# A change to a kernel

A Trainium2 kernel in raw Bass. Each change is traced through the code before it is run; then its result is given, and at the end why.

## The inputs

The reference program's inputs, by name, type and shape:

~~~text
x: float32 [6250, 128]
src: int32 [106250]
dst: int32 [106250]
edge_attr_16: float32 [106250, 16]
edge_attr_3: float32 [106250, 3]
edge_weight: float32 [106250]
edge_weight1: float32 [106250, 1]
L0_gnn_Wq: float32 [128, 128]
L0_gnn_bq: float32 [128]
L0_gnn_Wk: float32 [128, 128]
L0_gnn_bk: float32 [128]
L0_gnn_Wv: float32 [128, 128]
L0_gnn_bv: float32 [128]
L0_gnn_We1: float32 [128, 1]
L0_gnn_be1: float32 [128]
L0_gnn_We2: float32 [8, 128]
L0_gnn_be2: float32 [8]
L0_gnn_Wo: float32 [128, 128]
L0_gnn_bo: float32 [128]
L0_gnn_ln_g: float32 [128]
L0_gnn_ln_b: float32 [128]
L1_gnn_W_l: float32 [128, 128]
L1_gnn_b_l: float32 [128]
L1_gnn_W_r: float32 [128, 128]
L1_gnn_b_r: float32 [128]
L1_gnn_att: float32 [4, 32]
L1_gnn_bias: float32 [128]
L2_gnn_W: float32 [128, 128]
L2_gnn_att_src: float32 [128]
L2_gnn_att_dst: float32 [128]
L2_gnn_bias: float32 [128]
L2_gnn_gamma: float32 [128]
L2_gnn_beta: float32 [128]
L3_gnn_Wr0: float32 [128, 128]
L3_gnn_br0: float32 [128]
L3_gnn_Ws0: float32 [128, 128]
L3_gnn_Wr1: float32 [128, 128]
L3_gnn_br1: float32 [128]
L3_gnn_Ws1: float32 [128, 128]
~~~

## The kernel

This version passes the check below. Parts that the changes do not touch are left out, as marked.

~~~python
from contextlib import ExitStack, contextmanager
import concourse.bass as bass
from concourse import mybir
P = 128
N = 6250
E = 106250
D = 128
NB = 50
NP = NB * P
G = 7
R = 126
W = G * P
T = R * G
EP = T * P
SLOTS = 3
CB = 5
NC = NB // CB
assert EP >= E + N and NP >= N + P and R % SLOTS == 0 and R % 2 == 0 and NC * CB == NB and NC % 2 == 0
H0, H1 = 8, 4
HB = 50
# ... lines 21 to 30 left out
class Stage:
    def __init__(self, nc, name, stack):
        self.nc, self.name, self.stack, self.sems = nc, name, stack, []
    def sem(self, name):
        s = self.nc.alloc_semaphore(f"{self.name}_{name}")
        self.sems.append(s)
        return s
    def sb(self, name, shape, dt=F32):
        return self.stack.enter_context(self.nc.sbuf_tensor(f"{self.name}_{name}", shape, dt))
# ... lines 40 to 44 left out
        st = Stage(nc, name, stack)
# ... lines 46 to 48 left out
class Chain:
    def __init__(self, eng, sem):
        self.eng, self.sem, self.n = eng, sem, 0
    def __call__(self, ins):
# ... lines 53 to 58 stand in the diff
def per_tile(ap, g=G):
    return ap.rearrange("p (o n) -> p o n", o=1).to_broadcast([ap.shape[0], g, ap.shape[1]])
def group(col, gi, width=1):
    return col[:, bass.ds(gi * (G * width), G * width)]
# ... lines 63 to 67 left out
        sb = lambda n, s, dt=F32: keep.enter_context(nc.sbuf_tensor(f"{name}_{n}", s, dt))
        self.other = sb("other", [P, T], I32)
# ... lines 70 to 77 left out
def constants(nc, keep):
# ... lines 79 to 81 left out
    sb = lambda n, s, dt=F32: keep.enter_context(nc.sbuf_tensor(f"const_{n}", s, dt))
    c.ident, c.ident_bf = sb("ident", [P, P]), sb("ident_bf", [P, P], BF16)
    c.lane, c.column = sb("lane", [P, 1]), sb("column", [P, P])
    c.before, c.after = sb("before", [P, P]), sb("after", [P, P])
    c.ones = sb("ones", [P, P])
    with stage(nc, "constants") as st:
        made, ones_ready, ident_ready, bf_ready = (st.sem(n) for n in ("made", "ones", "ident", "bf"))
        with nc.Block() as block:
# ... lines 90 to 107 left out
            def _(dve):
                dve.wait_ge(ident_ready, 2)
# ... lines 110 to 124 stand in the diff
        ps_counts, ps_sums = st.ps("counts", [P, 512]), st.ps("sums", [P, 512])
        loaded, steps, paid, split = (st.sem(n) for n in ("loaded", "steps", "paid", "split"))
        cleared, hot_ready, hot_used, counted, copied, summed = (
            st.sem(n) for n in ("cleared", "hot_ready", "hot_used", "counted", "copied", "summed"))
        with nc.Block() as block:
            @block.sync
            def _(sp):
                for buf, src in ((key, key_d), (other, other_d), (weight, weight_d), (real, real_d)):
                    sp.dma_start(buf[:], src).then_inc(loaded, 16)
                sp.wait_ge(loaded, 64)
            @block.scalar
            def _(act):
                act.wait_ge(loaded, 64)
# ... lines 138 to 168 stand in the diff
                link(dve.tensor_tensor(upto[:], upto[:], totals[:], ALU.subtract))
                link(dve.tensor_tensor(first[:], upto[:], ps_sums[:, 0:HB], ALU.add))
            @block.tensor
# ... lines 172 to 187 stand in the diff
        same, rank, at = st.sb("same", [P, G, P]), st.sb("rank", [P, 2, G]), st.sb("at", [P, 2, G])
        picked = st.sb("picked", [P, G, HB])
        at_i = st.sb("at_i", [P, 2, G], I32)
        pay_slot = st.sb("pay_slot", [P, 2, G, 4])
        running = st.sb("running", [P, 2, HB])
        ps_lo, ps_key = st.ps("lo", [P, 8, P]), st.ps("key", [P, 8, P])
        ps_run, ps_look = st.ps("run", [P, 512]), st.ps("look", [P, G, 64])
        (spread, keys_read, lo_t_ready, ran, snapped, looked, picked_s, look_read, ranked, placed, staged, slot_free,
         pool_go, at_ready) = (
            st.sem(n) for n in ("spread", "keys_read", "lo_t", "ran", "snapped", "looked", "picked", "look_read",
# ... lines 198 to 217 stand in the diff
                        a = lo_bf[:, col].to_broadcast([P, P])
                        b = hi_bf[:, col].to_broadcast([P, P])
                        pe.matmul(ps_lo[:, j, :], a, c.ident_bf[:], start=True, stop=True)
# ... lines 221 to 227 stand in the diff
                    for j in range(G):
                        k = (s * G + j) % 2
# ... lines 230 to 240 stand in the diff
                    for s in range(2):
                        gi = 2 * i + s
                        act.wait_ge(slot_free, gi + 1)
                        act.copy(pay_slot[:, s].rearrange("p g f -> p (g f)"),
                                 group(pay[:].rearrange("p t f -> p (t f)"), gi, 4)).then_inc(staged, 1)
                        for j in range(G):
                            k = (s * G + j) % 2
                            act.wait_ge(ran, gi * G + (j + 1))
# ... lines 249 to 269 stand in the diff
                    dve.tensor_reduce(at[:, s], picked[:], AX.X, ALU.add).then_inc(picked_s, 1)
                    dve.wait_ge(picked_s, gi + 1)
                    dve.wait_ge(slot_free, gi + 1)
                    dve.tensor_tensor(at_i[:, s], at[:, s], rank[:, s], ALU.add).then_inc(at_ready, 1)
# ... lines 274 to 280 stand in the diff
                    for s in range(2):
                        gi = 2 * i + s
                        pool.wait_ge(staged, gi + 1)
                        pool.wait_ge(at_ready, gi + 1)
                        pool.sem_inc(pool_go, 1)
                        for j in range(G):
                            pool.indirect_dma_start(
                                o.payload, bass.IndirectOffsetOnAxis(ap=at_i[:, s, j:j + 1].bitcast(U32), axis=0),
                                pay_slot[:, s, j, :], None).then_inc(scattered[s], 16)
            @block.sync
            def _(sp):
                sp.sem_inc(slot_free, 2)
                with sp.Fori(0, R // 2) as i:
                    for s in range(2):
                        sp.wait_ge(scattered[s], 16 * G * (i + 1))
                        sp.sem_inc(slot_free, 1)
    with stage(nc, f"rows_{o.name}") as st:
        rows = st.sb("rows", [R, W, 4])
        key, rel = st.sb("key", [R, W]), st.sb("rel", [R, W])
# ... lines 300 to 302 left out
        loaded, steps, based, based2, turned = (st.sem(n) for n in ("loaded", "steps", "based", "based2", "turned"))
# ... lines 304 to 360 left out
        turned, copied = st.sem("turned"), st.sem("copied")
# ... lines 362 to 391 left out
def transpose_weights(nc, c, name, pairs):
    with stage(nc, name) as st:
        ps = st.ps("turn", [P, len(pairs), 512])
        turned, copied = st.sem("turned"), st.sem("copied")
        with nc.Block() as block:
            @block.tensor
            def _(pe):
                for n, (dst, src) in enumerate(pairs):
                    k, m = src.shape
                    pe.transpose(ps[0:m, n, 0:k], src, c.ident[0:k, 0:k]).then_inc(turned, 1)
            @block.vector
            def _(dve):
                for n, (dst, src) in enumerate(pairs):
                    k, m = src.shape
                    dve.wait_ge(turned, n + 1)
                    dve.tensor_copy(dst, ps[0:m, n, 0:k]).then_inc(copied, 1)
                dve.wait_ge(copied, len(pairs))
def node_tables(nc, c, name, x, weight, bias, out_w, tables, dots=None):
    with stage(nc, name) as st:
        xs, xt, y = st.sb("xs", [P, 2, CB, D]), st.sb("xt", [P, 2, CB, D]), st.sb("y", [P, 2, CB, out_w])
        prod, dot = st.sb("prod", [P, CB, D]), st.sb("dot", [P, 2, CB])
        ps_t, ps_y = st.ps("t", [P, 8, P]), st.ps("y", [P, CB, 512])
        xs_ready, turned, xt_ready, multiplied, y_ready, dot_ready, slot_free = (
            st.sem(n) for n in ("xs_ready", "turned", "xt_ready", "multiplied", "y_ready", "dot_ready", "slot_free"))
        stored = [st.sem(f"stored{s}") for s in range(2)]
        n_st = len(tables) + (dots is not None)
# ... lines 418 to 433 stand in the diff
                        pe.wait_ge(xs_ready, n + 1)
                        for q in range(CB):
                            mm = pe.transpose(ps_t[:, q, :], xs[:, s, q, :], c.ident[:])
                        mm.then_inc(turned, 1)
                        pe.wait_ge(xt_ready, n + 1)
                        pe.wait_ge(y_ready, n + 1)
                        for q in range(CB):
                            mm = pe.matmul(ps_y[:, q, 0:out_w], xt[:, s, q, :], weight, start=True, stop=True)
                        mm.then_inc(multiplied, 1)
            @block.vector
            def _(dve):
                dve.sem_inc(y_ready, 1)
# ... lines 446 to 452 stand in the diff
                            dve.tensor_tensor(y[:, s], ps_y[:, :, 0:out_w], per_tile(bias, CB), ALU.add).then_inc(y_ready, 1)
                        if dots is not None:
                            dve.wait_ge(y_ready, n + 2)
                            dve.tensor_tensor(prod[:], y[:, s, :, 0:D], per_tile(dots[0], CB),
                                              ALU.mult).then_inc(dot_ready, 1)
                            dve.wait_ge(dot_ready, 2 * n + 1)
# ... lines 459 to 464 stand in the diff
                        sp.wait_ge(y_ready, n + 2)
                        if dots is not None:
                            sp.wait_ge(dot_ready, 2 * n + 2)
                        for table, c0, w in tables:
                            sp.dma_start(table[bass.ds(n * (CB * P), CB * P), :].rearrange("(q p) d -> p q d", p=P),
                                         y[:, s, :, c0:c0 + w]).then_inc(stored[s], 16)
                        if dots is not None:
                            with nc.allow_non_contiguous_dma(reason="one value per node"):
                                sp.dma_start(dots[1][bass.ds(n * (CB * P), CB * P), :].rearrange("(q p) o -> p (q o)", p=P),
                                             dot[:, s]).then_inc(stored[s], 16)
                    for s in range(2):
                        sp.wait_ge(stored[s], (16 * n_st) * (i + 1))
                        sp.sem_inc(slot_free, 1)
def edge_scores(nc, c, o, name, table, table_w, window, window_w, spill, spill_at, scores, heads, mode, k):
    with stage(nc, name) as st:
# ... lines 480 to 487 left out
        (idx_staged, rel_staged, spread, hot_ready, expanded, consumed, reduced, scored, spill_done, pool_go, multiplied,
         leaked) = (
            st.sem(n) for n in ("idx_staged", "rel_staged", "spread", "hot_ready", "expanded", "consumed", "reduced",
                                "scored", "spill_done", "pool_go", "multiplied", "leaked"))
        gathered, win_loaded, spilled = ([st.sem(f"{n}{s}") for s in range(SLOTS)]
                                         for n in ("gathered", "win_loaded", "spilled"))
        bias_mode = mode == "dot"
        if bias_mode:
            length = st.sb("length", [P, SLOTS, G])
            hidden = st.sb("hidden", [P, G, P])
            ps_len, ps_bias = st.ps("len", [P, 8, P]), st.ps("bias", [P, G, H0])
# ... lines 499 to 511 stand in the diff
                    gi = SLOTS * i + s
                    act.wait_ge(consumed, gi + 1)
                    act.copy(idx[:, s], group(o.other, gi)).then_inc(idx_staged, 1)
                    act.copy(rel[:, s], group(o.rel_bf, gi)).then_inc(rel_staged, 1)
                    if bias_mode:
                        act.copy(length[:, s], group(o.weight, gi)).then_inc(len_staged, 1)
                    _, base = nc.values_load_multi_w_load_instructions(
                        o.base[0:1, bass.ds(gi * 8, 8)], engines=[act.engine], min_val=0, max_val=N,
                        skip_runtime_bounds_check_because="keys are node numbers")
                    with nc.allow_non_contiguous_dma(reason="a row of one value per node"):
                        for j in range(G):
                            act.dma_start(win[:, s, j, :], window[bass.ds(base[j], P), :]).then_inc(win_loaded[s], 16)
                def hidden_layer(i, s):
                    gi = SLOTS * i + s
                    if bias_mode:
                        act.wait_ge(len_spread, gi + 1)
                        act.wait_ge(biased, gi + 1)
                        act.activation(hidden[:], ps_len[:, 0:G, :], ACT.Silu, bias=k["be1"],
# ... lines 530 to 536 stand in the diff
                    for s in range(SLOTS):
                        gi = SLOTS * i + s
                        pool.wait_ge(idx_staged, gi + 1)
                        pool.wait_ge(spill_done, gi + 1)
                        pool.sem_inc(pool_go, 1)
                        for j in range(G):
                            pool.indirect_dma_start(
                                rows[:, s, j, :], None, table,
                                bass.IndirectOffsetOnAxis(ap=idx[:, s, j:j + 1].bitcast(U32), axis=0)
                            ).then_inc(gathered[s], 16)
            @block.sync
            def _(sp):
                sp.sem_inc(spill_done, SLOTS)
# ... lines 550 to 561 left out
            def _(pe):
                def spread_columns(i, s):
# ... lines 564 to 566 left out
                    for j in range(G):
                        mm = pe.matmul(ps_rel[:, j, :], rel[:, s, j:j + 1].to_broadcast([P, P]), c.ident_bf[:],
                                       start=True, stop=True)
                    mm.then_inc(spread, 1)
                    if bias_mode:
                        pe.wait_ge(len_staged, gi + 1)
                        pe.wait_ge(hid_ready, gi + 1)
                        for j in range(G):
                            mm = pe.matmul(ps_len[:, j, :], length[:, s, j:j + 1].to_broadcast([P, P]), c.ident[:],
                                           start=True, stop=True)
                        mm.then_inc(len_spread, 1)
                def expand_windows(i, s):
                    gi = SLOTS * i + s
                    pe.wait_ge(hot_ready, gi + 2)
                    pe.wait_ge(win_loaded[s], (16 * G) * (i + 1))
                    pe.wait_ge(consumed, gi + SLOTS)
                    for j in range(G):
                        mm = pe.matmul(ps_x[:, j, 0:window_w], hot_t[:, s, j, :], win[:, s, j, :], start=True, stop=True)
                    mm.then_inc(expanded, 1)
                    if bias_mode:
                        pe.wait_ge(hid_ready, gi + 2)
                        pe.wait_ge(scored, gi + 1)
                        for j in range(G):
                            mm = pe.matmul(ps_bias[:, j, :], hidden[:, j, :], k["we2t"], start=True, stop=True)
# ... lines 591 to 597 stand in the diff
                    gi = SLOTS * i + s
                    dve.wait_ge(spread, gi + 1)
                    dve.tensor_scalar(hot_t[:, s], ps_rel[:, 0:G, :], c.lane[:, 0:1], None,
                                      ALU.is_equal).then_inc(hot_ready, 1)
                def score(i, s):
# ... lines 603 to 606 left out
                    out = scores[:, bass.ds(gi * (G * heads), G * heads)]
                    if mode == "dot":
                        dve.tensor_tensor(prod[:], ps_x[:, 0:G, :], rows[:, s, :, 0:D], ALU.mult).then_inc(consumed, 1)
                        dve.wait_ge(consumed, gi + (SLOTS + 1))
                        dve.tensor_reduce(red[:], prod[:].rearrange("p g (h d) -> p (g h) d", h=heads),
                                          AX.X, ALU.add).then_inc(reduced, 1)
# ... lines 613 to 617 left out
                    elif mode == "gat2":
                        dve.tensor_tensor(prod[:], ps_x[:, 0:G, :], rows[:, s], ALU.add).then_inc(consumed, 1)
# ... lines 620 to 622 left out
                        dve.tensor_tensor(prod[:], act_m[:], per_tile(k["att"]), ALU.mult).then_inc(multiplied, 1)
                        dve.wait_ge(multiplied, gi + 1)
                        dve.tensor_reduce(out, prod[:].rearrange("p g (h d) -> p (g h) d", h=heads),
                                          AX.X, ALU.add).then_inc(scored, 1)
                    else:
                        dve.tensor_tensor(prod[:], rows[:, s], per_tile(k["att"]), ALU.mult).then_inc(multiplied, 1)
                        dve.wait_ge(multiplied, gi + 1)
                        dve.tensor_reduce(red[:], prod[:], AX.X, ALU.add).then_inc(reduced, 1)
                        dve.wait_ge(reduced, gi + 1)
                        dve.tensor_tensor(act_m[:, 0, 0:G], ps_x[:, 0:G, 0], red[:], ALU.add).then_inc(consumed, 1)
                        dve.wait_ge(consumed, gi + (SLOTS + 1))
                        dve.scalar_tensor_tensor(out, act_m[:, 0, 0:G], 0.2, act_m[:, 0, 0:G],
                                                 ALU.mult, ALU.max).then_inc(scored, 1)
# ... lines 636 to 642 stand in the diff
        rows = st.sb("rows", [P, SLOTS, G, D])
        hot, msg = st.sb("hot", [P, SLOTS, G, P]), st.sb("msg", [P, SLOTS, G, D])
        idx = st.sb("idx", [P, SLOTS, G], I32)
        ps_sum = st.ps("sum", [P, SLOTS, 8, P])
        ready, hot_ready, summed, idx_staged, pool_go = (
            st.sem(n) for n in ("ready", "hot_ready", "summed", "idx_staged", "pool_go"))
        loaded = [st.sem(f"loaded{s}") for s in range(SLOTS)]
        per_slot = 16 * (G if spill is None else 1)
        parts = [acc, st.sb("odd", [P, NP])]
        turns = [(G + 1) // 2, G // 2]
        added = [st.sem("added_even"), st.sem("added_odd")]
        def messages(eng, i, s):
            w = alpha[:, bass.ds((SLOTS * i + s) * (G * heads), G * heads)]
            eng.tensor_tensor(msg[:, s].rearrange("p g (h d) -> p (g h) d", h=heads),
                              rows[:, s].rearrange("p g (h d) -> p (g h) d", h=heads),
                              over_tiles(w, D // heads), ALU.mult).then_inc(ready, 1)
        with nc.Block() as block:
# ... lines 660 to 699 left out
            def _(dve):
                def one_hot(i, s):
                    dve.tensor_tensor(hot[:, s], per_tile(c.column[:]), over_tiles(group(o.rel, SLOTS * i + s), P),
                                      ALU.is_equal).then_inc(hot_ready, 1)
                    if spill is None:
                        dve.wait_ge(loaded[s], per_slot * (i + 1))
                        messages(dve, i, s)
                def add(i, s):
                    gi = SLOTS * i + s
                    _, base = nc.values_load_multi_w_load_instructions(
                        o.base[0:1, bass.ds(gi * 8, 8)], engines=[dve.engine], min_val=0, max_val=N,
                        skip_runtime_bounds_check_because="keys are node numbers")
                    dve.wait_ge(summed, gi + (SLOTS + 1))
                    for j in range(G):
                        at = parts[j % 2][:, bass.ds(base[j], P)]
                        dve.wait_ge(added[j % 2], gi * turns[j % 2] + (j // 2 + 1))
                        dve.tensor_tensor(at, at, ps_sum[:, s, j, :], ALU.add).then_inc(added[j % 2], 1)
                for part, done in zip(parts, added):
# ... lines 718 to 729 stand in the diff
                dve.wait_ge(added[0], R * turns[0] + 2)
            @block.tensor
            def _(pe):
                pe.sem_inc(summed, SLOTS)
                with pe.Fori(0, R // SLOTS) as i:
                    for s in range(SLOTS):
                        gi = SLOTS * i + s
                        pe.wait_ge(hot_ready, gi + 1)
                        pe.wait_ge(ready, gi + (SLOTS + 1))
                        for j in range(G):
                            mm = pe.matmul(ps_sum[:, s, j, :], msg[:, s, j, :], hot[:, s, j, :], start=True, stop=True)
                        mm.then_inc(summed, 1)
def segment_softmax(nc, c, o, name, scores, heads, first):
    with stage(nc, name) as st:
# ... lines 744 to 752 left out
            st.sem(n) for n in ("steps", "turned", "copied", "last_ready", "row_turned", "row_ready", "col_turned",
                                "exp_in", "exp_out", "max_in", "max_t", "max_row", "max_all", "done"))
        n_carry = heads * (2 if first else 4)
        cols = scores[:].rearrange("p (r g h) -> p g h r", g=G, h=heads)
        with nc.Block() as block:
            @block.tensor
            def _(pe):
                for h in range(heads):
                    if h >= 2:
                        pe.wait_ge(copied, h - 1)
                    for t in range(G):
                        mm = pe.transpose(ps_turn[0:R, h % 2, t, :], cols[:, t, h, :], c.ident[:])
                    mm.then_inc(turned, 1)
                if first:
                    for h in range(heads):
                        pe.wait_ge(max_in, 1)
                        mm = pe.transpose(ps_col[0:1, 0:R] if h % 2 else ps_row[0:1, 0:R], col_max[:, h:h + 1],
# ... lines 770 to 825 left out
                    link(dve.tensor_scalar(neg[:], first["real"], BIG, -BIG, ALU.mult, ALU.add))
# ... lines 827 to 876 left out
        steps, turn_ready, sined = st.sem("steps"), st.sem("turn_ready"), st.sem("sined")
# ... lines 878 to 899 left out
def batch_norm_relu(nc, acc, k):
    with stage(nc, "batch_norm") as st:
        sq = st.sb("sq", [P, N])
        m, scale, ss = st.sb("m", [P, 1]), st.sb("scale", [P, 1]), st.sb("ss", [P, 1])
        steps, centred, squared, scaled, out = (st.sem(n) for n in ("steps", "centred", "squared", "scaled", "out"))
        var_ready, rooted = st.sem("var_ready"), st.sem("rooted")
        a = acc[:, 0:N]
        with nc.Block() as block:
# ... lines 908 to 923 left out
            def _(act):
# ... lines 925 to 927 left out
                act.wait_ge(var_ready, 1)
                act.activation(scale[:], m[:], ACT.Sqrt).then_inc(rooted, 1)
# ... lines 930 to 932 left out
def node_update(nc, c, name, acc, x, mode, k):
    with stage(nc, name) as st:
        at, xs, xt = (st.sb(n, [P, 2, CB, D]) for n in ("at", "xs", "xt"))
        h, y, z = st.sb("h", [P, CB, D]), st.sb("y", [P, CB, D]), st.sb("z", [P, 2, CB, D])
        stats, mv = st.sb("stats", [P, CB, 6]), st.sb("mv", [P, CB, 2])
        ve, inverse, rs = st.sb("ve", [P, CB]), st.sb("inverse", [P, CB]), st.sb("rs", [P, CB])
        var_ready, rs_ready, stats_go = st.sem("var_ready"), st.sem("rs_ready"), st.sem("stats_go")
        ps_y, ps_t = st.ps("y", [P, 2, 8, P]), st.ps("t", [P, 2, 8, P])
        at_ready, xs_ready, turned, xt_ready, multiplied, steps, slot_free, z_ready = (
            st.sem(n) for n in ("at_ready", "xs_ready", "turned", "xt_ready", "multiplied", "steps", "slot_free",
                                "z_ready"))
        stored = [st.sem(f"stored{s}") for s in range(2)]
        own = mode in ("conv", "last")
        store = {"conv": k.get("table"), "last": k.get("out")}.get(mode)
        n_norms = {"attend": 2, "plain": 1, "conv": 0, "last": 1}[mode]
        n_steps = {"attend": 5, "plain": 1 + (k.get("b") is not None), "conv": 3, "last": 3}[mode] + n_norms * (2 * CB + 3)
# ... lines 949 to 967 stand in the diff
                    for s in range(2):
                        n = 2 * i + s
                        pe.wait_ge(at_ready, n + 1)
                        if own:
                            pe.wait_ge(xs_ready, n + 1)
                            for q in range(CB):
                                mm = pe.transpose(ps_t[:, s, q, :], xs[:, s, q, :], c.ident[:])
                            mm.then_inc(turned, 1)
                            pe.wait_ge(xt_ready, n + 1)
                        for q in range(CB):
                            out_q = ps_y[:, s, q, :]
                            if mode == "plain":
                                mm = pe.transpose(out_q, at[:, s, q, :], c.ident[:])
                            elif mode == "attend":
                                mm = pe.matmul(out_q, at[:, s, q, :], k["w"], start=True, stop=True)
                            else:
                                pe.matmul(out_q, at[:, s, q, :], k["wr"], start=True, stop=False)
                                mm = pe.matmul(out_q, xt[:, s, q, :], k["ws"], start=False, stop=True)
                        mm.then_inc(multiplied, 1)
            @block.vector
            def _(dve):
                dve.sem_inc(slot_free, 2)
                with dve.Fori(0, NC // 2) as i:
                    for s in range(2):
                        n = 2 * i + s
                        count, norms = [0], [0]
                        def link(*several):
                            for ins in several:
                                count[0] += 1
                                ins.then_inc(steps, 1)
                            dve.wait_ge(steps, n * n_steps + count[0])
                        def layer_norm(dst, src):
# ... lines 1000 to 1005 left out
                            dve.wait_ge(rs_ready, n * n_norms + norms[0])
# ... lines 1007 to 1010 left out
                        dve.wait_ge(multiplied, n + 1)
# ... lines 1012 to 1014 left out
                        if mode == "attend":
                            link(dve.tensor_tensor(y[:], product, xb, ALU.add))
                            layer_norm(h[:], y[:])
                            link(dve.tensor_tensor(y[:], h[:], per_tile(k["g"], CB), ALU.mult))
                            link(dve.tensor_tensor(h[:], y[:], per_tile(k["be"], CB), ALU.add))
                            link(dve.tensor_tensor(y[:], h[:], xb, ALU.add))
                            layer_norm(xb, y[:])
                        elif mode == "plain":
                            link(dve.tensor_tensor(y[:], product, xb, ALU.add))
                            layer_norm(xb, y[:])
                        elif mode == "conv":
                            link(dve.tensor_scalar(k["nodes"][:, bass.ds(n * CB, CB), :], product, 0.0, None, ALU.max))
                            link(dve.tensor_scalar(z[:, s], product, 0.0, None, ALU.max))
                            dve.sem_inc(z_ready, 1)
                        else:
                            link(dve.tensor_scalar(y[:], product, 0.0, None, ALU.max))
                            link(dve.tensor_tensor(h[:], y[:], xb, ALU.add))
                            layer_norm(z[:, s], h[:])
                            dve.sem_inc(z_ready, 1)
                        assert count[0] == n_steps, (mode, count[0], n_steps)
                        if store is None:
                            dve.sem_inc(slot_free, 1)
            if store is not None:
                @block.sync
                def _(sp):
                    with sp.Fori(0, NC // 2) as i:
                        for s in range(2):
                            n = 2 * i + s
                            sp.wait_ge(z_ready, n + 1)
                            sp.dma_start(store[bass.ds(n * (CB * P), CB * P), :].rearrange("(q p) d -> p q d", p=P),
                                         z[:, s]).then_inc(stored[s], 16)
                        for s in range(2):
                            sp.wait_ge(stored[s], 16 * (i + 1))
                            sp.sem_inc(slot_free, 1)
def gnn_kernel(nc, out, x_in, src, dst, length, edge_weight, real, p):
    with ExitStack() as keep:
        sb = lambda n, s, dt=F32: keep.enter_context(nc.sbuf_tensor(n, s, dt))
        dram = lambda n, s: nc.dram_tensor(n, s, F32).ap()
        c = constants(nc, keep)
# ... lines 1054 to 1065 stand in the diff
            we1, be1, be2 = lsb("we1", [P, 1]), lsb("be1", [P, 1]), lsb("be2", [P, H0])
            bo, ln_g, ln_b = lsb("bo", [P, D]), lsb("ln_g", [P, D]), lsb("ln_b", [P, D])
# ... lines 1068 to 1081 left out
            cutoff(nc, by_src, cut)
            edge_scores(nc, c, by_src, "scores0", kv_table, 2 * D, q_table, D, spill, D, scores, H0, "dot",
                        {"we1": we1[:, 0:1], "be1": be1[:, 0:1], "we2t": we2t[:]})
            segment_softmax(nc, c, by_src, "softmax0", scores, H0,
                            {"real": by_src.real[:], "cut": cut[:], "be2": be2})
# ... lines 1087 to 1093 stand in the diff
        h_w, att_src, att_dst = sb("h_w", [P, D]), sb("att_src", [P, D]), sb("att_dst", [P, D])
        bias2, gamma, beta = sb("bias2", [P, 1]), sb("gamma", [P, 1]), sb("beta", [P, 1])
        conv_w, conv_b = sb("conv_w", [P, 4, D]), sb("conv_b", [P, 2, D])
        column = lambda v: v.rearrange("(d o) -> d o", o=1)
# ... lines 1098 to 1136 left out
        rows, real = st.sb("rows", [R, W, 4]), st.sb("real", [R, W])
# ... lines 1138 to 1185 left out
~~~

## The check

Each version is built for the chip and then run in the instruction-level simulator with its race detector on. The run must end, and the outputs must be finite and agree with the reference within bounds. A version can fail by a data race, a semaphore race, a deadlock, NaN or inf, wrong values, a read of memory that it has not written, or a refusal by the build. The simulator fills memory that was never written with NaN and refuses most reads of bytes that still belong to an earlier tile.

## Change 1, to the kernel above

~~~diff
--- before.py
+++ after.py
@@ -53,6 +53,18 @@
         self.n += 1
         ins.then_inc(self.sem, 1)
         self.eng.wait_ge(self.sem, self.n)
+def pipelined(eng, rounds, slots, prepare, finish):
+    def steps(i, more):
+        for s in range(slots):
+            if s + 1 < slots:
+                prepare(i, s + 1)
+            elif more:
+                prepare(i + 1, 0)
+            finish(i, s)
+    prepare(0, 0)
+    with eng.Fori(0, rounds - 1) as i:
+        steps(i, True)
+    steps(rounds - 1, False)
 def over_tiles(ap, inner):
     g = ap.shape[1]
     return ap.rearrange("p (g o) -> p g o", o=1).to_broadcast([ap.shape[0], g, inner])
@@ -110,15 +122,16 @@
                 dve.tensor_copy(c.ident_bf[:], c.ident[:]).then_inc(bf_ready, 1)
                 dve.wait_ge(bf_ready, 1)
     return c
-def sort_edges(nc, c, o, key_d, other_d, weight_d, real_d):
+def sort_edges(nc, c, o, key_d, other_d, weight_d, real_d, counts, counted_before, count_next=None):
     with stage(nc, f"load_{o.name}") as st:
         key, other = st.sb("key", [P, T], I32), st.sb("other", [P, T], I32)
         weight, real = st.sb("weight", [P, T]), st.sb("real", [P, T])
         bits = st.sb("bits", [P, T], I32)
-        key_f, lo, hi = st.sb("key_f", [P, T]), st.sb("lo", [P, T]), st.sb("hi", [P, T])
-        lo_bf, hi_bf = st.sb("lo_bf", [P, T], BF16), st.sb("hi_bf", [P, T], BF16)
+        lo_bf, hi, hi_bf = (st.sb(n, [P, T], BF16) for n in ("lo_bf", "hi", "hi_bf"))
         pay = st.sb("pay", [P, T, 4])
-        counts, totals = st.sb("counts", [P, HB]), st.sb("totals", [P, HB])
+        totals = st.sb("totals", [P, HB])
+        if count_next is not None:
+            next_lo, next_hi = st.sb("next_lo", [P, T], BF16), st.sb("next_hi", [P, T], BF16)
         upto, first = st.sb("upto", [P, HB]), st.sb("first", [P, HB])
         one_lo, one_hi = st.sb("one_lo", [P, 2, G, P], BF16), st.sb("one_hi", [P, 2, G, HB], BF16)
         zero = st.sb("zero", [P, P], BF16)
@@ -138,31 +151,37 @@
                 for f, buf in enumerate((key, other, weight, real)):
                     act.copy(pay[:, :, f], buf[:]).then_inc(paid, 1)
                 act.wait_ge(paid, 4)
-                act.wait_ge(counted, 1)
-                act.copy(counts[:], ps_counts[:, 0:HB]).then_inc(copied, 1)
-                act.wait_ge(copied, 1)
+                if not counted_before:
+                    act.wait_ge(counted, 1)
+                    act.copy(counts[:], ps_counts[:, 0:HB]).then_inc(copied, 1)
+                    act.wait_ge(copied, 1)
             @block.vector
             def _(dve):
                 link = Chain(dve, steps)
                 dve.memset(zero[:], 0.0).then_inc(cleared, 1)
                 dve.wait_ge(loaded, 64)
-                link(dve.tensor_copy(key_f[:], key[:]))
                 link(dve.tensor_single_scalar(bits[:], key[:], P - 1, ALU.bitwise_and))
-                link(dve.tensor_copy(lo[:], bits[:]))
                 link(dve.tensor_copy(lo_bf[:], bits[:]))
                 link(dve.tensor_single_scalar(bits[:], key[:], 7, ALU.arith_shift_right))
                 link(dve.tensor_copy(hi[:], bits[:]))
                 link(dve.tensor_scalar(hi_bf[:], hi[:], float(P), None, ALU.mult))
-                dve.sem_inc(hot_used, 2)
-                with dve.Fori(0, R // 2) as i:
-                    for s in range(2):
-                        gi = 2 * i + s
-                        dve.wait_ge(hot_used, gi + 1)
-                        dve.tensor_tensor(one_lo[:, s], per_tile(c.column[:]), over_tiles(group(lo, gi), P),
-                                          ALU.is_equal).then_inc(hot_ready, 1)
-                        dve.tensor_tensor(one_hi[:, s], per_tile(c.column[:, 0:HB]), over_tiles(group(hi, gi), HB),
-                                          ALU.is_equal).then_inc(hot_ready, 1)
-                dve.wait_ge(hot_ready, 2 * R)
+                dve.wait_ge(paid, 4)
+                if count_next is not None:
+                    link(dve.tensor_single_scalar(bits[:], other[:], P - 1, ALU.bitwise_and))
+                    link(dve.tensor_copy(next_lo[:], bits[:]))
+                    link(dve.tensor_single_scalar(bits[:], other[:], 7, ALU.arith_shift_right))
+                    link(dve.tensor_copy(next_hi[:], bits[:]))
+                if not counted_before:
+                    dve.sem_inc(hot_used, 2)
+                    with dve.Fori(0, R // 2) as i:
+                        for s in range(2):
+                            gi = 2 * i + s
+                            dve.wait_ge(hot_used, gi + 1)
+                            dve.tensor_tensor(one_lo[:, s], per_tile(c.column[:]), over_tiles(group(lo_bf, gi), P),
+                                              ALU.is_equal).then_inc(hot_ready, 1)
+                            dve.tensor_tensor(one_hi[:, s], per_tile(c.column[:, 0:HB]), over_tiles(group(hi, gi), HB),
+                                              ALU.is_equal).then_inc(hot_ready, 1)
+                    dve.wait_ge(hot_ready, 2 * R)
                 dve.wait_ge(summed, 1)
                 link(dve.tensor_copy(totals[:], ps_sums[:, 64:64 + HB]))
                 link(dve.tensor_tensor_scan(upto[:], c.ones[:, 0:HB], totals[:], 0.0, ALU.mult, ALU.add))
@@ -172,16 +191,17 @@
             def _(pe):
                 pe.wait_ge(cleared, 1)
                 pe.matmul(ps_counts[:, 0:HB], zero[:], zero[:, 0:HB], start=True, stop=True, skip_group_check=True)
-                with pe.Fori(0, R // 2) as i:
-                    for s in range(2):
-                        gi = 2 * i + s
-                        pe.wait_ge(hot_ready, 2 * gi + 2)
-                        for j in range(G):
-                            mm = pe.matmul(ps_counts[:, 0:HB], one_lo[:, s, j, :], one_hi[:, s, j, :],
-                                           start=False, stop=True, skip_group_check=True)
-                        mm.then_inc(hot_used, 1)
-                pe.matmul(ps_sums[:, 448:450], zero[:], zero[:, 0:2], start=True, stop=True).then_inc(counted, 1)
-                pe.wait_ge(copied, 1)
+                if not counted_before:
+                    with pe.Fori(0, R // 2) as i:
+                        for s in range(2):
+                            gi = 2 * i + s
+                            pe.wait_ge(hot_ready, 2 * gi + 2)
+                            for j in range(G):
+                                mm = pe.matmul(ps_counts[:, 0:HB], one_lo[:, s, j, :], one_hi[:, s, j, :],
+                                               start=False, stop=True, skip_group_check=True)
+                            mm.then_inc(hot_used, 1)
+                    pe.matmul(ps_sums[:, 448:450], zero[:], zero[:, 0:2], start=True, stop=True).then_inc(counted, 1)
+                    pe.wait_ge(copied, 1)
                 pe.matmul(ps_sums[:, 0:HB], c.after[:], counts[:], start=True, stop=True)
                 pe.matmul(ps_sums[:, 64:64 + HB], c.ones[:], counts[:], start=True, stop=True).then_inc(summed, 1)
         one_lo_t = st.sb("one_lo_t", [P, 2, G, P])
@@ -198,20 +218,14 @@
                                 "ranked", "placed", "staged", "slot_free", "pool_go", "at_ready"))
         hot2_ready = st.sem("hot2_ready")
         scattered = [st.sem(f"scattered{s}") for s in range(2)]
-        def pipelined(eng, prepare, finish):
-            prepare(0, 0)
-            with eng.Fori(0, R // 2 - 1) as i:
-                prepare(2 * i + 1, 1)
-                finish(2 * i, 0)
-                prepare(2 * i + 2, 0)
-                finish(2 * i + 1, 1)
-            prepare(R - 1, 1)
-            finish(R - 2, 0)
-            finish(R - 1, 1)
+        if count_next is not None:
+            next_one_lo, next_one_hi = st.sb("next_one_lo", [P, 2, G, P], BF16), st.sb("next_one_hi", [P, 2, G, HB], BF16)
+            next_ready, next_copied = st.sem("next_ready"), st.sem("next_copied")
         with nc.Block() as block:
             @block.tensor
             def _(pe):
-                def spread_keys(gi, s):
+                def spread_keys(i, s):
+                    gi = 2 * i + s
                     pe.wait_ge(keys_read, gi + 1)
                     for j in range(G):
                         col = bass.ds(gi * G + j, 1)
@@ -221,7 +235,8 @@
                         pe.matmul(ps_key[:, j, :], a, c.ident_bf[:], start=True, stop=False)
                         mm = pe.matmul(ps_key[:, j, :], b, c.ident_bf[:], start=False, stop=True)
                     mm.then_inc(spread, 1)
-                def look_up(gi, s):
+                def look_up(i, s):
+                    gi = 2 * i + s
                     pe.wait_ge(lo_t_ready, gi + 1)
                     pe.wait_ge(hot2_ready, 2 * gi + 2)
                     pe.wait_ge(look_read, gi + 1)
@@ -230,11 +245,18 @@
                         pe.wait_ge(snapped, gi * G + (j + 1))
                         pe.matmul(ps_run[:, 0:HB], one_lo[:, s, j, :], one_hi[:, s, j, :], start=False, stop=True,
                                   skip_group_check=True).then_inc(ran, 1)
+                        if count_next is not None:
+                            if j == 0:
+                                pe.wait_ge(next_ready, 2 * gi + 2)
+                            pe.matmul(ps_counts[:, 0:HB], next_one_lo[:, s, j, :], next_one_hi[:, s, j, :], start=False,
+                                      stop=True, skip_group_check=True)
                         pe.matmul(ps_look[:, j, 0:HB], one_lo_t[:, s, j, :], running[:, k, :],
                                   start=True, stop=True).then_inc(looked, 1)
+                if count_next is not None:
+                    pe.matmul(ps_counts[:, 0:HB], zero[:], zero[:, 0:HB], start=True, stop=True, skip_group_check=True)
                 pe.matmul(ps_run[:, 0:HB], c.ident[:], first[:], start=True, stop=True,
                           skip_group_check=True).then_inc(ran, 1)
-                pipelined(pe, spread_keys, look_up)
+                pipelined(pe, R // 2, 2, spread_keys, look_up)
             @block.scalar
             def _(act):
                 with act.Fori(0, R // 2) as i:
@@ -249,21 +271,28 @@
                             act.copy(running[:, k, :], ps_run[:, 0:HB]).then_inc(snapped, 1)
             @block.vector
             def _(dve):
-                def compare(gi, s):
-                    dve.tensor_tensor(one_lo[:, s], per_tile(c.column[:]), over_tiles(group(lo, gi), P),
+                def compare(i, s):
+                    gi = 2 * i + s
+                    dve.tensor_tensor(one_lo[:, s], per_tile(c.column[:]), over_tiles(group(lo_bf, gi), P),
                                       ALU.is_equal).then_inc(hot2_ready, 1)
                     dve.tensor_tensor(one_hi[:, s], per_tile(c.column[:, 0:HB]), over_tiles(group(hi, gi), HB),
                                       ALU.is_equal).then_inc(hot2_ready, 1)
+                    if count_next is not None:
+                        dve.tensor_tensor(next_one_lo[:, s], per_tile(c.column[:]), over_tiles(group(next_lo, gi), P),
+                                          ALU.is_equal).then_inc(next_ready, 1)
+                        dve.tensor_tensor(next_one_hi[:, s], per_tile(c.column[:, 0:HB]),
+                                          over_tiles(group(next_hi, gi), HB), ALU.is_equal).then_inc(next_ready, 1)
                     dve.wait_ge(spread, gi + 1)
                     dve.tensor_scalar(one_lo_t[:, s], ps_lo[:, 0:G, :], c.lane[:, 0:1], None,
                                       ALU.is_equal).then_inc(lo_t_ready, 1)
                     for j in range(G):
-                        dve.scalar_tensor_tensor(same[:, j, :], ps_key[:, j, :], key_f[:, bass.ds(gi * G + j, 1)],
+                        dve.scalar_tensor_tensor(same[:, j, :], ps_key[:, j, :], pay[:, bass.ds(gi * G + j, 1), 0],
                                                  c.before[:], ALU.is_equal, ALU.mult,
                                                  accum_out=rank[:, s, j:j + 1]).then_inc(ranked, 1)
                     dve.wait_ge(ranked, gi * G + G)
                     dve.sem_inc(keys_read, 1)
-                def place(gi, s):
+                def place(i, s):
+                    gi = 2 * i + s
                     dve.wait_ge(looked, gi * G + G)
                     dve.tensor_tensor(picked[:], one_hi[:, s], ps_look[:, :, 0:HB], ALU.mult).then_inc(look_read, 1)
                     dve.wait_ge(look_read, gi + 2)
@@ -274,7 +303,10 @@
                     dve.wait_ge(at_ready, gi + 1)
                 dve.sem_inc(keys_read, 1)
                 dve.sem_inc(look_read, 1)
-                pipelined(dve, compare, place)
+                pipelined(dve, R // 2, 2, compare, place)
+                if count_next is not None:
+                    dve.tensor_copy(count_next[:], ps_counts[:, 0:HB]).then_inc(next_copied, 1)
+                    dve.wait_ge(next_copied, 1)
             @block.gpsimd
             def _(pool):
                 with pool.Fori(0, R // 2) as i:
@@ -418,16 +450,16 @@
         with nc.Block() as block:
             @block.scalar
             def _(act):
-                act.sem_inc(slot_free, 2)
                 with act.Fori(0, NC // 2) as i:
                     for s in range(2):
                         n = 2 * i + s
-                        act.wait_ge(slot_free, n + 1)
+                        act.wait_ge(multiplied, n + 1)
                         act.copy(xs[:, s], x[:, bass.ds(n * CB, CB), :]).then_inc(xs_ready, 1)
                         act.wait_ge(turned, n + 1)
                         act.copy(xt[:, s], ps_t[:, 0:CB, :]).then_inc(xt_ready, 1)
             @block.tensor
             def _(pe):
+                pe.sem_inc(multiplied, 2)
                 with pe.Fori(0, NC // 2) as i:
                     for s in range(2):
                         n = 2 * i + s
@@ -446,7 +478,8 @@
                 with dve.Fori(0, NC // 2) as i:
                     for s in range(2):
                         n = 2 * i + s
-                        dve.wait_ge(multiplied, n + 1)
+                        dve.wait_ge(multiplied, n + 3)
+                        dve.wait_ge(slot_free, n + 1)
                         if bias is None:
                             dve.tensor_copy(y[:, s], ps_y[:, :, 0:out_w]).then_inc(y_ready, 1)
                         else:
@@ -459,6 +492,7 @@
                             dve.tensor_reduce(dot[:, s], prod[:], AX.X, ALU.add).then_inc(dot_ready, 1)
             @block.sync
             def _(sp):
+                sp.sem_inc(slot_free, 2)
                 with sp.Fori(0, NC // 2) as i:
                     for s in range(2):
                         n = 2 * i + s
@@ -499,13 +533,6 @@
             len_staged, len_spread, hid_ready, biased = (
                 st.sem(n) for n in ("len_staged", "len_spread", "hid_ready", "biased"))
         with nc.Block() as block:
-            def staggered(eng, prepare, finish):
-                with eng.Fori(0, R // SLOTS) as i:
-                    prepare(i, 0)
-                    for s in range(1, SLOTS):
-                        prepare(i, s)
-                        finish(i, s - 1)
-                    finish(i, SLOTS - 1)
             @block.scalar
             def _(act):
                 def columns_and_windows(i, s):
@@ -530,7 +557,7 @@
                                        scale=k["we1"]).then_inc(hid_ready, 1)
                 if bias_mode:
                     act.sem_inc(hid_ready, 1)
-                staggered(act, columns_and_windows, hidden_layer)
+                pipelined(act, R // SLOTS, SLOTS, columns_and_windows, hidden_layer)
             @block.gpsimd
             def _(pool):
                 with pool.Fori(0, R // SLOTS) as i:
@@ -591,7 +618,7 @@
                         mm.then_inc(biased, 1)
                 if bias_mode:
                     pe.sem_inc(biased, 1)
-                staggered(pe, spread_columns, expand_windows)
+                pipelined(pe, R // SLOTS, SLOTS, spread_columns, expand_windows)
             @block.vector
             def _(dve):
                 def one_hot(i, s):
@@ -636,7 +663,7 @@
                 dve.sem_inc(consumed, SLOTS)
                 dve.sem_inc(hot_ready, 1)
                 dve.sem_inc(scored, 1)
-                staggered(dve, one_hot, score)
+                pipelined(dve, R // SLOTS, SLOTS, one_hot, score)
                 dve.wait_ge(scored, R + 1)
 def weighted_sum(nc, c, o, name, acc, alpha, heads, spill=None, table=None):
     with stage(nc, name) as st:
@@ -718,12 +745,7 @@
                     dve.memset(part[:], 0.0).then_inc(done, 1)
                 if spill is None:
                     dve.sem_inc(ready, SLOTS)
-                with dve.Fori(0, R // SLOTS) as i:
-                    one_hot(i, 0)
-                    for s in range(1, SLOTS):
-                        one_hot(i, s)
-                        add(i, s - 1)
-                    add(i, SLOTS - 1)
+                pipelined(dve, R // SLOTS, SLOTS, one_hot, add)
                 for done, n in zip(added, turns):
                     dve.wait_ge(done, R * n + 1)
                 dve.tensor_tensor(acc[:], acc[:], parts[1][:], ALU.add).then_inc(added[0], 1)
@@ -949,19 +971,21 @@
         with nc.Block() as block:
             @block.scalar
             def _(act):
-                with act.Fori(0, NC // 2) as i:
-                    for s in range(2):
-                        n = 2 * i + s
-                        act.wait_ge(slot_free, n + 1)
-                        act.copy(at[:, s].rearrange("p q d -> p (q d)"),
-                                 acc[:, bass.ds(n * (CB * P), CB * P)]).then_inc(at_ready, 1)
-                        if own:
-                            act.copy(xs[:, s], k["own"][:, bass.ds(n * CB, CB), :]).then_inc(xs_ready, 1)
-                            act.wait_ge(turned, n + 1)
-                            act.copy(xt[:, s], ps_t[:, s, 0:CB, :]).then_inc(xt_ready, 1)
-                        for l in range(n_norms):
-                            act.wait_ge(var_ready, n * n_norms + (l + 1))
-                            act.activation(rs[:], inverse[:], ACT.Sqrt).then_inc(rs_ready, 1)
+                def operands(i, s):
+                    n = 2 * i + s
+                    act.wait_ge(slot_free, n + 1)
+                    act.copy(at[:, s].rearrange("p q d -> p (q d)"),
+                             acc[:, bass.ds(n * (CB * P), CB * P)]).then_inc(at_ready, 1)
+                    if own:
+                        act.copy(xs[:, s], k["own"][:, bass.ds(n * CB, CB), :]).then_inc(xs_ready, 1)
+                        act.wait_ge(turned, n + 1)
+                        act.copy(xt[:, s], ps_t[:, s, 0:CB, :]).then_inc(xt_ready, 1)
+                def roots(i, s):
+                    n = 2 * i + s
+                    for l in range(n_norms):
+                        act.wait_ge(var_ready, n * n_norms + (l + 1))
+                        act.activation(rs[:], inverse[:], ACT.Sqrt).then_inc(rs_ready, 1)
+                pipelined(act, NC // 2, 2, operands, roots)
             @block.tensor
             def _(pe):
                 with pe.Fori(0, NC // 2) as i:
@@ -1054,12 +1078,13 @@
         by_src, by_dst = Order(nc, "src", keep), Order(nc, "dst", keep)
         x, acc = sb("x_nodes", [P, NB, D]), sb("acc", [P, NP])
         scores = sb("scores", [P, T * H0])
+        src_counts, dst_counts = sb("src_counts", [P, HB]), sb("dst_counts", [P, HB])
         spill = dram("spill", [R * P, G * D])
         by_dst.real = None
         with ExitStack() as first_layer:
             lsb = lambda n, s, dt=F32: first_layer.enter_context(nc.sbuf_tensor(n, s, dt))
             by_src.real, by_src.length = lsb("real_row", [R, W]), lsb("length_row", [R, W])
-            sort_edges(nc, c, by_src, src, dst, length, real)
+            sort_edges(nc, c, by_src, src, dst, length, real, src_counts, False, dst_counts)
             w_raw = lsb("w_raw", [P, 4, D])
             we2_raw, we2t = lsb("we2_raw", [H0, D]), lsb("we2t", [D, H0])
             qkv_w, qkv_b, wo_t = lsb("qkv_w", [P, 3 * D]), lsb("qkv_b", [P, 3 * D]), lsb("wo_t", [P, D])
@@ -1087,7 +1112,7 @@
             weighted_sum(nc, c, by_src, "sum0", acc, scores, H0, spill=spill)
             node_update(nc, c, "update0", acc, x, "attend",
                         {"w": wo_t[:], "b": bo[:], "g": ln_g[:], "be": ln_b[:]})
-        sort_edges(nc, c, by_dst, dst, src, edge_weight, real)
+        sort_edges(nc, c, by_dst, dst, src, edge_weight, real, dst_counts, True)
         scores1 = scores[:, 0:T * H1]
         lr_w, lr_b = sb("lr_w", [P, 2 * D]), sb("lr_b", [P, 2 * D])
         att, bias1 = sb("att", [P, D]), sb("bias1", [P, D])
~~~

### Trace

1. Hunks in order.
   - `pipelined(eng, rounds, slots, prepare, finish)`: new shared helper.
   - `sort_edges`, first block: `key_f` and fp32 `lo` go, `hi` becomes bf16, `next_lo`/`next_hi` are new, `counts` is passed in, counting is conditional, `dve.wait_ge(paid, 4)` is added.
   - `sort_edges`, second block: calls of `pipelined`; `next_one_lo`/`next_one_hi`, `next_ready`, `next_copied`; extra matmuls into `ps_counts`; `pay[..., 0]` as a scalar.
   - `node_tables`: `act` waits on `multiplied` (seeded 2), `dve` on `multiplied` n+3 and `slot_free` n+1, `sp` seeds `slot_free`.
   - `edge_scores`: `staggered` becomes `pipelined`.
   - `weighted_sum`: `pipelined` with `one_hot`, `add`.
   - `node_update`: `act` split into `operands` and `roots` under `pipelined`.
   - `gnn_kernel`: `src_counts`, `dst_counts`, and the two calls.

2. Helper order, slots 2, rounds 63: prepare(0,0); then for i=0..61 prepare(i,1), finish(i,0), prepare(i+1,0), finish(i,1); last prepare(62,1), finish(62,0), finish(62,1). This is the sequence of the removed local `pipelined`, with gi = 0..125 each once. With slots 3 and rounds 42, item gi+1 is prepared before gi is finished, 126 items in all.

3. Who writes the renamed operands? `pay[:, :, 0]` is written by `act.copy(pay[:, :, f], buf[:])` from `key`, and `dve` waits `paid` 4 in block one. `pay[:, bass.ds(gi*G+j,1), 0]` is [P,1], fp32, SBUF: a legal pointer scalar. `lo_bf` holds 0..127 and `hi` at most 49, both exact in bf16; `hi_bf` is a multiple of 128 up to 6272, exact too. `bits` is reused only under `link`, which waits for each instruction.

4. Counting the next key. The second call sorts by `dst`, which is `other` in the first call, so the counts are of the same array. Block two clears `ps_counts` with a `start=True` matmul on PE, then adds. Look-up gi waits `next_ready` 2gi+2: 2 at gi=0, 128 at 63, 252 at 125; `compare` supplies two per gi before it waits `spread`. Can `compare` gi+2 overwrite `next_one_lo[:, s]` too soon? `place` gi precedes it and waits `looked` gi·7+7; the last look-up matmul follows the last count matmul, and the Trainium skill's tensor-engine page says matmuls complete in program order. The final `tensor_copy` follows `looked` 882 on the same grounds, so the bank is quiet. In the second call `counts` was written under `next_copied` in the earlier stage. Banks: counts 1, sums 1, lo 2, key 2, run 1, look 1 = 8, unchanged.

5. `node_tables`. `act` at n=2 waits `multiplied` 3 = 2 seeds + chunk 0, so `xs[:,0]` and `xt[:,0]` are no longer read. `ps_t` is protected because PE waits `xt_ready` for chunk n-1 before its chunk n transposes. `dve` at n=0 waits `multiplied` 3, hence chunk 0. Writing `y[:,0]` at n=2 needs `slot_free` 3; `sp` gives it after stores of n=0 and n=1, which need `y_ready` 3 only. PE at n=2 needs `y_ready` 3, raised at n=1. No cycle, and `dot` has the same protection.

6. `edge_scores` across a round boundary: does prepare(i+1,0) wait on score(i,2)? `columns_and_windows` for gi+1 waits `consumed` gi+2, meaning score gi-2. With the bias, `spread_columns` gi+1 waits `hid_ready` gi+2, meaning hidden gi; that waits `biased` gi+1, meaning expand gi-1, already behind it on PE. `one_hot` gi+1 follows `score` gi-1, so `hot_t` slot of gi-2 is free. The omitted `sp` spill loop gates only `pool`; the printed preparations do not await its gathers. Closed as far as printed.

7. `weighted_sum`: `ps_sum[:, s]` for gi is rewritten after `hot_ready` gi+1. `one_hot` gi now follows `add` gi-2, whose waits on `added` (for j=0, (gi-2)·4+1) cover every add of gi-3, the slot's last reader. Safe. `loaded[s]` for (i+1,0) is awaited before `add(i,2)`; the loader's lines are left out.

8. `node_update`, `act` order at NC=10, rounds 5: operands n=0, operands 1, roots 0, operands 2, roots 1, operands 3, roots 2. Previously roots 1 came before the wait for n=2. Does `operands` for n=2 depend on roots 1? It does `act.wait_ge(slot_free, n + 1)`, so 3, against a seed of 2.
   - Without a store (`attend`, `plain`), `dve.sem_inc(slot_free, 1)` ends chunk 0, which needs only roots 0. Value 3 is reached; these modes proceed.
   - With a store, `sp` alone increments. Its round waits `z_ready` 1, stores, waits `z_ready` 2, stores, and only then runs `sp.wait_ge(stored[s], 16 * (i + 1))` and `sp.sem_inc(slot_free, 1)`. The third unit therefore needs chunk 1 finished on `dve`.

9. Which store mode needs roots? `conv` has `n_norms` 0, so `roots` is empty; `dve` raises `z_ready` for chunk 1 unaided. `last` has `n_norms` 1 and `store` = `k.get("out")`. Its chunk 1 runs `layer_norm(z[:, s], h[:])`, which waits `rs_ready`, n·n_norms + norms[0] = 1·1+1 = 2. The printed increments come from the `activation` in `roots`, one per chunk; the second is roots 1, which stands behind operands 2 on `act`.

   The circle: `act` at operands 2 waits `slot_free` 3; `sp` waits `z_ready` 2; `dve` in chunk 1 waits `rs_ready` 2; that increment is queued on `act` after operands 2. No other line raises `slot_free` when `store` is set. The call of mode `last` is in omitted lines; a mode writing `z` and keyed on `out` only makes sense with a store, and it is the layer that fills the kernel's output.

10. Space: in the first sort 10584 bytes of fp32 become 1764 + 3528 + 4984, and the counts add little; no growth of note. The new semaphores are few.

11. Weighing: sorting, tables, scores and sums close on printed waits. The circle in mode `last` does not depend on timing and arises in round 0. Everything before it should run correctly, so the forecast is a hang at operands 2 of the last `node_update`, resting on that mode being called with `out`.

Verdict before the run: it deadlocks (chance of passing: 5 in 100).

### Result

The version deadlocked.

~~~text
DeadlockException: Deadlock detected!
simulate(): machine quiescent with 6 timeline(s) still parked — deadlock:
  Core 0: SP waits for DVE, DVE waits for ACT, ACT waits for SP.
  The program has branches, so an instruction said to be still to come may never run.
  Core 0: SP is stuck at I-12487 (FusedRegOps, just before kernel.py:1068): conv1_z_ready (Sem110) is 1 and must be >= 2. DVE I-11697 (EventSemaphore, just before kernel.py:1037) adds 1 on each pass of its loop, and DVE is stuck in that loop at I-11746; 1 more instruction would add to it.
  Core 0: DVE is stuck at I-11746 (TensorTensor, kernel.py:1031): conv1_rs_ready (Sem101) is 1 and must be >= 2. ACT I-11541 (Activation, kernel.py:987) adds 1 on each pass of its loop, and ACT is stuck in that loop at I-12477; 3 more instructions would add to it.
  Core 0: ACT is stuck at I-12477 (FusedRegOps, just before kernel.py:977): conv1_slot_free (Sem109) is 2 and must be >= 3. SP I-11791 (EventSemaphore, just after kernel.py:1068) would add 1, but comes 3 instructions after I-12487, where SP is stuck; 1 more instruction would add to it.
  Core 0: PE is stuck at I-11592 (EventSemaphore, just before kernel.py:998): conv1_at_ready (Sem103) is 2 and must be >= 3. ACT I-11520 (TensorCopy, kernel.py:977) adds 1 on each pass of its loop, and ACT is stuck in that loop at I-12477; 2 more instructions would add to it.
  ... the rest is left out
~~~

## Trying a fix

Steps 8 and 9 found it: `conv1_slot_free` 2 of 3 holds `act`, `conv1_rs_ready` 1 of 2 `dve`, `conv1_z_ready` 1 of 2 `sp`; `pe`'s `conv1_at_ready` 2 of 3 follows. The repair must free chunk 0 on its own store, before `sp` awaits chunk 1.

~~~diff
--- before.py
+++ after.py
@@ -1068,5 +1068,4 @@
                             sp.dma_start(store[bass.ds(n * (CB * P), CB * P), :].rearrange("(q p) d -> p q d", p=P),
                                          z[:, s]).then_inc(stored[s], 16)
-                        for s in range(2):
                             sp.wait_ge(stored[s], 16 * (i + 1))
                             sp.sem_inc(slot_free, 1)
~~~

Operands n+2 now needs only the store of chunk n, hence roots n, which `act` has already queued: slot_free 3 after store 0, 4 after store 1. Each store still gets its full wait before `z[:, s]` is rewritten, totals are unchanged, and `sp` raises the count in order. `conv` shares the loop and closes likewise. No semaphore or memory is added. The risk left is a fault behind the deadlock, in lines that are left out. Chance of passing: 91 in 100.

The patched version passed the check.

The run confirms the forecast: the deadlock is gone, and no second fault showed; the patched version was not run on a chip. The patch cures the fault but adds more order than needed: the store of an odd chunk is issued only after the store before it has landed, so the two no longer overlap, in `conv` as well. `node_tables` still frees its slots in pairs, but its ACT loop no longer awaits `slot_free`. The "must" before the patch is too strong: with the old order on ACT, roots 1 before operands 2, the batched release closes too, though that takes back the pipelining of this loop.

## Why change 1 failed

The rule, from the code, is that an in-order queue cannot pass a wait whose increment depends on its own later instruction.

The old loop ran both roots before the n=2 wait, so the batched release on SP was harmless there.

A chip would hang too: no timing enters, and the Trainium skill's page on hangs names unsatisfiable waits. Not run on a chip.

The trace in hindsight. The verdict before the run was right; steps 8 and 9 decided it. Step 5 has one false word: stores "which need `y_ready` 3 only". With `dots` set, SP also runs `sp.wait_ge(dot_ready, 2 * n + 2)`, 4 at n=1; the conclusion holds, since DVE raises that itself. Step 6's remark on the omitted SP spill loop, and the loader that step 7 leaves open, rested on left-out lines, as did step 9's call of mode `last`. The stuck `layer_norm` in `conv1`, a stage with a store, settles that such a call exists. The run reached `conv1`, so the earlier stages did not hang; the patched version keeps their changes.

To carry over. When a loop is software-pipelined so that the next item's preparation comes before this item's finish, check, for each mode, that every count the preparation waits for can be reached without that finish or anything queued behind it on the same engine. A batched release is one place to look, as here, with SP freeing either slot only after it has issued the stores of both chunks.
